# A change to a kernel

A Trainium2 kernel in raw Bass for eight cores. Each change is traced through the code before it is run; then its result is given, and at the end why.

## The inputs

From the reference program:

~~~python
kernel_name = 'mk_seq_preln_d1_jaxref_2048_523892'
def setup_inputs(seed: int = 0):
    np.random.seed(seed)
    _w = jnp.asarray
    def _L0_attn_setup():
        import jax, jax.numpy as jnp
        import numpy as np
        DIM = 2048
        N_HEAD = 16
        HEAD_DIM = DIM // N_HEAD
        key = jax.random.key(seed)
        k1, k2, k3 = jax.random.split(key, 3)
        B, N = (8, 4096)
        x = jax.random.normal(k1, (B, N, DIM), dtype=jnp.float32)
        w_qkv = jax.random.normal(k2, (3 * DIM, DIM), dtype=jnp.float32) * DIM ** (-0.5)
        w_proj = jax.random.normal(k3, (DIM, DIM), dtype=jnp.float32) * DIM ** (-0.5)
        return {'x': x, 'w_qkv': w_qkv, 'w_proj': w_proj}
    _L0_attn_in = _L0_attn_setup()
    def _L0_ffn_setup():
        import jax, jax.numpy as jnp
        import numpy as np
        LHS_BITS = 8
        RHS_BITS = 8
        def fake_quant(x, bits, axes):
            qmax = 2.0 ** (bits - 1) - 1.0
            amax = jnp.max(jnp.abs(x), axis=axes, keepdims=True)
            scale = jnp.where(amax > 0, amax / qmax, jnp.ones_like(amax))
            q = jnp.clip(jnp.round(x / scale), -qmax, qmax) * scale
            return x + jax.lax.stop_gradient(q - x)
        key = jax.random.key(seed)
        k1, k2, k3 = jax.random.split(key, 3)
        B, S, D, F = (4, 2048, 2048, 2048)
        x = jax.random.normal(k1, (B, S, D), dtype=jnp.float32)
        kernel = jax.random.normal(k2, (D, F), dtype=jnp.float32) * (1.0 / np.sqrt(D))
        bias = jax.random.normal(k3, (F,), dtype=jnp.float32) * 0.02
        return {'x': x, 'kernel': kernel, 'bias': bias}
    _L0_ffn_in = _L0_ffn_setup()
    _d = {
        "L0_attn_x": _L0_attn_in["x"],
        "L0_attn_w_qkv": _L0_attn_in["w_qkv"],
        "L0_attn_w_proj": _L0_attn_in["w_proj"],
        "L0_ffn_kernel": _L0_ffn_in["kernel"],
        "L0_ffn_bias": _L0_ffn_in["bias"],
    }
    _x0 = _d["L0_attn_x"]
    _d["L0_attn_x"] = jax.random.normal(jax.random.fold_in(jax.random.key(seed), 1), (1, 8192, 2048), dtype=_x0.dtype)
    del _x0
    return _d
~~~

## The kernel

This version passes the check below.

~~~python
import numpy as np
import ml_dtypes
import concourse.bass as bass
import concourse.mybir as mybir
from concourse.bass_utils import run_bass_kernel_spmd
BF = ml_dtypes.bfloat16
F32 = mybir.dt.float32
BF16 = mybir.dt.bfloat16
AF = mybir.ActivationFunctionType
ALU = mybir.AluOpType
AX = mybir.AxisListType
NL, D, H, HD, E = 1024, 2048, 16, 128, 6144
NT, NC, NE, NG = 8, 16, 48, 32
SCALE = float(HD) ** -0.5
EPS = 1e-5
GUARD = 1e-30
Q = 1.0 / 127.0
MAGIC = 12582912.0
NW = 6
HEADE = 4
TAILE = NW
PREP0, PREPN = 4, 4
JOBS = ([(e, 0) for e in range(HEADE)] + [(e, 1) for e in range(HEADE)]
        + [(e, h) for e in range(HEADE, NE - TAILE) for h in range(2)]
        + [(e, 0) for e in range(NE - TAILE, NE)]
        + [(e, 1) for e in range(NE - TAILE, NE)])
NJ = len(JOBS)
JIDX = {jb: j for j, jb in enumerate(JOBS)}
NQ = NJ - TAILE
P0 = TAILE
Y0 = P0 + 32
NS = Y0 + 32
YORD = ([(k, u) for u in range(4) for k in range(2)]
        + [(k, u) for k in range(2, NT) for u in range(4)])
YIDX = {ku: y for y, ku in enumerate(YORD)}
L0, LP = P0 + 5, 6
WP_WITH = {20: (0, 0), 23: (0, 1), 26: (1, 0), 29: (1, 1), 41: (0, 2), 42: (0, 3),
           43: (1, 2), 44: (1, 3), 45: (2, 0), 46: (2, 1), 47: (2, 2)}
SLOTB = (0, 1, 5)
def _qbank(j):
    if j >= NQ:
        return SLOTB[(j - NQ) % 3]
    return j % 5 if j < NQ - 10 else j % 3
QBANK = [_qbank(j) for j in range(NJ)]
QPREV = [max([i for i in range(j) if QBANK[i] == QBANK[j]], default=None)
         for j in range(NJ)]
def build_program():
    nc = bass.Bass("TRN2", target_bir_lowering=False)
    d_xatt = nc.dram_tensor("x_att", [NL, D], F32, kind="ExternalInput").ap()
    d_xres = nc.dram_tensor("x_res", [NL, D], F32, kind="ExternalInput").ap()
    d_wqkv = nc.dram_tensor("wqkv", [128 * NE, D], F32, kind="ExternalInput").ap()
    d_wp = nc.dram_tensor("wp", [512, 8192], F32, kind="ExternalInput").ap()
    d_wk = nc.dram_tensor("wk", [D, D], F32, kind="ExternalInput").ap()
    d_bias = nc.dram_tensor("bias", [1, D], F32, kind="ExternalInput").ap()
    d_ident = nc.dram_tensor("ident", [128, 128], BF16, kind="ExternalInput").ap()
    d_neg = nc.dram_tensor("neg", [128, 128], BF16, kind="ExternalInput").ap()
    d_out = nc.dram_tensor("out", [NL, D], F32, kind="ExternalOutput").ap()
    d_kq = nc.dram_tensor("kq_spill", [512, 8192], BF16).ap()
    d_bq = nc.dram_tensor("bq_spill", [1, D], F32).ap()
    BASE = 16640
    def A(name, shape, dt, offset):
        return nc.alloc_sbuf_tensor_at(name, shape, dt, offset=BASE + offset)
    aT = A("aT", [128, 16384], BF16, offset=0)
    qT = A("qT", [128, 16384], BF16, offset=32768)
    kT = A("kT", [128, 16384], BF16, offset=65536)
    vT = A("vT", [128, 16384], BF16, offset=98304)
    wpq = [A(f"wpq{u}", [128, 8192], BF16,
             offset=131072 + 16384 * u) for u in range(4)]
    wqb = [A(f"wqb{i}", [128, 2048], BF16, offset=180224 + 4096 * i)
           for i in range(NW)]
    Ebuf = [A(f"Ebuf{i}", [128, 512], BF16, offset=204800 + 1024 * i)
            for i in range(2)]
    aTT = [A(f"aTT{i}", [128, 512], BF16, offset=206848 + 1024 * i)
           for i in range(2)]
    ident = A("ident", [128, 128], BF16, offset=210944)
    neg = A("neg", [128, 128], BF16, offset=211200)
    cols = A("cols", [128, 312], F32, offset=211456)
    xbuf = [A(f"xbuf{t}", [128, 2048], F32,
              offset=(131072 + 8192 * t) if t < 6 else (65536 + 8192 * (t - 6)))
            for t in range(NT)]
    abuf = [A(f"abuf{i}", [128, 2048], BF16, offset=81920 + 4096 * i)
            for i in range(4)]
    wkf = [A(f"wkf{i}", [128, 2048], F32, offset=163840 + 8192 * i)
           for i in range(2)]
    kqr = [A(f"kqr{i}", [128, 2048], BF16, offset=155648 + 4096 * i)
           for i in range(2)]
    wkz = A("wkz", [128, 2048], F32, offset=139264)
    bia = A("bia", [128, 2048], F32, offset=65536)
    kM = A("kM", [128, 128], F32, offset=204800)
    kMT = A("kMT", [128, 128], F32, offset=205312)
    kE = A("kE", [128, 256], F32, offset=205824)
    kRow = [A(f"kRow{i}", [128, 256], F32, offset=206848 + 2048 * i)
            for i in range(2)]
    kSm = A("kSm", [128, 32], F32, offset=207872)
    sT = qT
    xqT = A("xqT", [128, 16384], BF16, offset=32768)
    xr = A("xr", [128, 16384], F32, offset=65536)
    kq = [A(f"kq{u}", [128, 8192], BF16,
            offset=16384 if u == 0 else 131072 + 16384 * (u - 1))
          for u in range(4)]
    V8 = [A(f"V8{i}", [128, 2048], BF16, offset=4096 * i) for i in range(2)]
    zb = A("zb", [128, 2048], F32, offset=8192)
    qx = A("qx", [128, 2048], BF16, offset=196608)
    bqb = A("bqb", [128, 2048], F32, offset=0)
    tt = [A(f"tt{i}", [128, 2048], F32,
            offset=180224 + 8192 * i if i < 2 else 200704) for i in range(3)]
    def cc(i, n=1):
        return cols[:, i:i + n]
    C_BN = [0, 24]
    C_BN2 = [48, 72]
    C_MV = [96 + 2 * t for t in range(8)]
    C_RS = [112 + t for t in range(8)]
    C_NB = [120 + t for t in range(8)]
    C_KA, C_KS, C_KR = 128, 129, 130
    C_NM = [164, 168]
    C_DEN = [180, 184]
    C_RD = [188, 192]
    C_MV2 = [196 + 2 * t for t in range(8)]
    C_NMU = [212 + t for t in range(8)]
    C_RS2 = [220 + t for t in range(8)]
    C_AM = [228 + t for t in range(8)]
    C_SC = [287 + t for t in range(8)]
    C_RR = [244 + t for t in range(8)]
    C_SX = [252 + t for t in range(8)]
    C_YM = [260, 262]
    C_SY = [268 + t for t in range(8)]
    C_RY = [276 + t for t in range(8)]
    C_EPS = 284
    C_NMG = 286
    pF = [nc.alloc_psum_tensor(f"pF{i}", [128, 512], F32) for i in range(6)]
    pH = [nc.alloc_psum_tensor(f"pH{i}", [128, 1024], BF16) for i in range(2)]
    sems, cnt = {}, {}
    def S_(name):
        if name not in sems:
            sems[name] = nc.semaphore(name).__enter__()
            cnt[name] = 0
        return sems[name]
    def inc(instr, name, k=1):
        h = S_(name)
        instr.then_inc(h, k)
        cnt[name] += k
        return (name, cnt[name])
    def wt(eng, handle):
        eng.wait_ge(S_(handle[0]), handle[1])
    def xr_half(b, h):
        c0 = 8192 * h + 1024 * b
        return xr[:, c0:c0 + 1024]
    def xr_quarter(b, u):
        c0 = 8192 * (u // 2) + 1024 * b + 512 * (u % 2)
        return xr[:, c0:c0 + 512]
    def xr_tile(b):
        return xr.rearrange("p (h b c) -> p b h c", h=2, b=8)[:, b, :, :]
    def halves(tile):
        return tile.rearrange("p (h c) -> p h c", h=2)
    def qkv_dst(e, h):
        T = (qT, kT, vT)[e // 16]
        return T.rearrange("p (x i t) -> p i x t", x=128, i=16, t=8)[
            :, e % 16, 64 * h:64 * h + 64, :]
    def qkv_src(j):
        return pF[QBANK[j]][:, :].rearrange("p (x t) -> p x t", x=64, t=8)
    def at_dst(t, hb):
        n0 = 128 * (t % 4)
        return aT.rearrange("p (h c n) -> p h c n", h=2, c=NC)[
            :, t // 4, 8 * hb:8 * hb + 8, n0:n0 + 128]
    def wait_job_evac(eng, j):
        if j % 2 == 0:
            eng.wait_ge(S_("qEvV"), j // 2 + 1)
        else:
            eng.wait_ge(S_("qEvS"), j // 2 + 1)
    with nc.Block() as blk:
        @blk.sync
        def _(sync):
            for t in range(NT):
                inc(sync.dma_start(xbuf[t][:, :],
                                   d_xatt[128 * t:128 * (t + 1), :]),
                    f"xL{t}", 16)
                if t == 0:
                    inc(sync.dma_start(ident[:, :], d_ident[:, :]), "cL", 16)
            inc(sync.dma_start(neg[:, :], d_neg[:, :]), "cN", 16)
            sync.wait_ge(S_("qMM"), 4)
            inc(sync.dma_start(wkf[0][:, :], d_wk[0:128, :]), "kL0", 16)
            inc(sync.dma_start(wkf[1][:, :], d_wk[128:256, :]), "kL1", 16)
            sync.wait_ge(S_("qMM"), 5)
            inc(sync.dma_start(bia[:, :], d_bias.partition_broadcast(128)),
                "bL", 16)
            sync.wait_ge(S_("bQ"), 1)
            inc(sync.dma_start(d_bq[:, :], bia[0:1, :]), "bSt", 16)
            for ft in range(NC):
                sync.wait_ge(S_("kZ"), ft + 1)
                if ft + 2 < NC:
                    inc(sync.dma_start(
                        wkf[ft % 2][:, :],
                        d_wk[128 * (ft + 2):128 * (ft + 3), :]),
                        f"kL{ft % 2}", 16)
                u, f4 = ft // 4, ft % 4
                sync.wait_ge(S_("kQ"), ft + 1)
                inc(sync.dma_start(
                    d_kq[128 * u:128 * (u + 1), 2048 * f4:2048 * (f4 + 1)],
                    kqr[ft % 2][:, :]), f"kSp{ft % 2}", 16)
            def v_transpose(b):
                if b == 0:
                    sync.wait_ge(S_("qEvV"), NQ // 2)
                    sync.wait_ge(S_("qEvS"), NQ // 2)
                elif b == 4:
                    sync.wait_ge(S_("qEvV"), NJ // 2)
                    sync.wait_ge(S_("qEvS"), NJ // 2)
                if b >= 2:
                    sync.wait_ge(S_("tO"), 4 * b - 4)
                inc(sync.dma_start_transpose(
                    V8[b % 2].rearrange("p (c n) -> p c n", c=NC),
                    vT[:, 2048 * b:2048 * (b + 1)]), f"vT{b}", 16)
            def l_transpose(b):
                sync.wait_ge(S_("lQ"), 2 * b + 2)
                inc(sync.dma_start_transpose(
                    xqT[:, 2048 * b:2048 * (b + 1)].rearrange(
                        "p (c n) -> p c n", c=NC), qx[:, :]), f"lT{b}", 16)
            def kq_load(u):
                if u == 0:
                    sync.wait_ge(S_("kSp0"), 128)
                    sync.wait_ge(S_("kSp1"), 128)
                    sync.wait_ge(S_("qMM"), NJ)
                else:
                    sync.wait_ge(S_("pMM"), 28 + u)
                inc(sync.dma_start(kq[u][:, :], d_kq[128 * u:128 * (u + 1), :]),
                    f"kqL{u}", 16)
            def out_store(k):
                sync.wait_ge(S_("yR"), k + 1)
                inc(sync.dma_start(
                    d_out[128 * k:128 * (k + 1), :].rearrange(
                        "p (h c) -> p h c", h=2), xr_tile(k)), "oS", 16)
            for b in range(5):
                v_transpose(b)
            kq_load(0)
            l_transpose(0)
            v_transpose(5)
            v_transpose(6)
            l_transpose(1)
            v_transpose(7)
            l_transpose(2)
            sync.wait_ge(S_("tO"), NG)
            sync.wait_ge(S_("bSt"), 16)
            inc(sync.dma_start(bqb[:, :], d_bq.partition_broadcast(128)),
                "bqL", 16)
            kq_load(1)
            l_transpose(3)
            kq_load(2)
            kq_load(3)
            l_transpose(4)
            out_store(0)
            l_transpose(5)
            out_store(1)
            l_transpose(6)
            out_store(2)
            out_store(3)
            l_transpose(7)
            for k in range(4, NT - 1):
                out_store(k)
            k = NT - 1
            for i, u in enumerate((3, 0, 2, 1)):
                sync.wait_ge(S_("yRq"), i + 1)
                inc(sync.dma_start(
                    d_out[128 * k:128 * (k + 1), 512 * u:512 * (u + 1)],
                    xr_quarter(k, u)), "oS", 16)
            sync.wait_ge(S_("oS"), 16 * (NT + 3))
        @blk.gpsimd
        def _(g):
            def wq_load(e):
                inc(g.dma_start(wqb[e % NW][:, :],
                                d_wqkv[128 * e:128 * (e + 1), :]),
                    f"wL{e % NW}", 16)
            def wp_load(u, i):
                inc(g.dma_start(wpq[u][:, 2048 * i:2048 * (i + 1)],
                                d_wp[128 * u:128 * (u + 1),
                                     2048 * i:2048 * (i + 1)]),
                    f"wpL{u}", 16)
            for e in range(NE):
                if e < 5:
                    g.wait_ge(S_(f"xL{e + 2 if e else 1}"), 16)
                if e >= NW:
                    g.wait_ge(S_("qMM"), JIDX[(e - NW, 1)] + 1)
                wq_load(e)
                if e == 41:
                    g.wait_ge(S_("kSp0"), 128)
                    g.wait_ge(S_("kSp1"), 128)
                if e in WP_WITH:
                    wp_load(*WP_WITH[e])
            wp_load(2, 3)
            for i in range(4):
                g.wait_ge(S_("qMM"), JIDX[(NE - TAILE + i, 1)] + 1)
                wp_load(3, i)
        @blk.scalar
        def _(s):
            def norm(t):
                s.wait_ge(S_("aVar"), t + 1)
                h = inc(s.activation(cc(C_RS[t]), cc(C_MV[t] + 1), AF.Ln,
                                     bias=cc(C_EPS)), "sS")
                wt(s, h)
                h = inc(s.activation(cc(C_RS[t]), cc(C_RS[t]), AF.Exp,
                                     scale=-0.5), "sS")
                wt(s, h)
                s.wait_ge(S_("aMu"), t + 1)
                h = inc(s.mul(cc(C_NB[t]), cc(C_NB[t]), cc(C_RS[t])), "sS")
                wt(s, h)
                if t >= 4:
                    s.wait_ge(S_("aT"), 2 * (t - 3))
                inc(s.activation(abuf[t % 4][:, :], xbuf[t][:, :], AF.Identity,
                                 bias=cc(C_NB[t]), scale=cc(C_RS[t])), "aN")
            def at_evac(t):
                s.wait_ge(S_("aT"), 2 * t + 2)
                src = pH[1][:, :].rearrange("p (c n) -> p c n", c=8)
                inc(s.copy(at_dst(t, 1), src), "aEvS")
            def q_evac(j):
                e, h = JOBS[j]
                s.wait_ge(S_("qMM"), j + 1)
                if e == 16:
                    s.wait_ge(S_("bSt"), 16)
                if e < 16:
                    inc(s.activation(qkv_dst(e, h), qkv_src(j), AF.Copy,
                                     scale=SCALE), "qEvS")
                else:
                    inc(s.copy(qkv_dst(e, h), qkv_src(j)), "qEvS")
            def k_round(ft):
                s.wait_ge(S_("kSc"), ft + 1)
                if ft >= 1:
                    s.wait_ge(S_("kQ"), ft)
                inc(s.activation(wkz.rearrange("p (c n) -> p c n", c=NC),
                                 wkf[ft % 2].rearrange("p (n c) -> p c n", c=NC),
                                 AF.Copy, bias=MAGIC), "kZ")
            def exps(g):
                s.wait_ge(S_("vMx"), g + 1)
                if g >= 2:
                    s.wait_ge(S_("tA"), g - 1)
                for j in range(4):
                    cs = slice(128 * j, 128 * (j + 1))
                    i = s.activation(Ebuf[g % 2][:, cs], pF[3 + g % 2][:, cs],
                                     AF.Exp, bias=cc(C_NM[g % 2] + j),
                                     accum_out=cc(C_DEN[g % 2] + j))
                inc(i, "sEx")
            def xres_load(b):
                s.wait_ge(S_("tS"), 4 * b + 4)
                s.wait_ge(S_(f"vT{b}"), 16)
                inc(s.dma_start(
                    xr_tile(b), d_xres[128 * b:128 * (b + 1), :].rearrange(
                        "p (h c) -> p h c", h=2)), f"xrL{b}", 16)
            def att_evac(g):
                s.wait_ge(S_("tA"), g + 1)
                if g >= 2:
                    s.wait_ge(S_("tO"), g - 1)
                inc(s.copy(aTT[g % 2][:, :], pH[g % 2][:, 0:512]), "sAT")
            def st_evac(g):
                s.wait_ge(S_("tO"), g + 1)
                inc(s.copy(sT[:, 512 * g:512 * (g + 1)], pF[2][:, :]), "sSt")
            def l_center(b, h):
                cs = slice(1024 * h, 1024 * (h + 1))
                if h == 0:
                    s.wait_ge(S_("lMu"), b + 1)
                    if b >= 1:
                        s.wait_ge(S_("lQ"), 2 * b)
                inc(s.activation(zb[:, cs], xr_half(b, h), AF.Identity,
                                 bias=cc(C_NMU[b])), "lC")
            def l_rstd(b):
                h = inc(s.activation(cc(C_RS2[b]), cc(C_MV2[b] + 1), AF.Ln,
                                     bias=cc(C_EPS)), "sS")
                wt(s, h)
                inc(s.activation(cc(C_RS2[b]), cc(C_RS2[b]), AF.Exp,
                                 scale=-0.5), "lRs")
            def l_round(b, h):
                cs = slice(1024 * h, 1024 * (h + 1))
                if h == 0:
                    s.wait_ge(S_("lR"), b + 1)
                inc(s.activation(zb[:, cs], zb[:, cs], AF.Copy,
                                 bias=MAGIC, scale=cc(C_RR[b])), "lZ")
            def y_round(k):
                s.wait_ge(S_("yS"), k + 1)
                h = inc(s.activation(tt[k % 3][:, :], tt[k % 3][:, :], AF.Copy,
                                     bias=MAGIC, scale=cc(C_RY[k])), "sS")
                wt(s, h)
                inc(s.activation(tt[k % 3][:, :], tt[k % 3][:, :], AF.Relu,
                                 bias=cc(C_NMG)), "yZ")
            s.wait_ge(S_("vNmg"), 1)
            s.wait_ge(S_("aVar0"), 1)
            inc(s.activation(cc(C_EPS + 1), cc(C_EPS), AF.Ln), "sS")
            norm(0)
            norm(1)
            at_evac(0)
            norm(2)
            at_evac(1)
            norm(3)
            at_evac(3)
            norm(4)
            norm(5)
            at_evac(4)
            q_evac(1)
            norm(6)
            at_evac(5)
            norm(7)
            at_evac(6)
            at_evac(7)
            for j in range(3, NQ):
                if j % 2 == 1:
                    q_evac(j)
                ft, ph = (j - PREP0) // PREPN, (j - PREP0) % PREPN
                if ph == 3 and 0 <= ft < NC:
                    k_round(ft)
            for sl in range(NS + 2):
                if sl >= 3 and sl - 3 < NG:
                    st_evac(sl - 3)
                if 1 <= sl <= TAILE and (NQ + sl - 1) % 2 == 1:
                    q_evac(NQ + sl - 1)
                if sl < NG:
                    exps(sl)
                if sl < NG and sl % 4 == 3:
                    xres_load(sl // 4)
                if 1 <= sl and sl - 1 < NG:
                    att_evac(sl - 1)
                b, r = (sl - L0) // LP, (sl - L0) % LP
                if 0 <= b < NT:
                    if r < 2:
                        l_center(b, r)
                    if r == 0:
                        l_rstd(b)
                    if 3 <= r < 5:
                        l_round(b, r - 3)
                r = sl - Y0 - 5
                if r in (3, 4):
                    y_round(r - 3)
                if r >= 8 and r % 4 == 0 and r // 4 < NT - 1:
                    y_round(r // 4)
            k = NT - 1
            s.wait_ge(S_("yS"), NT)
            for u in range(2):
                cs = slice(512 * u, 512 * (u + 1))
                h = inc(s.activation(tt[k % 3][:, cs], tt[k % 3][:, cs], AF.Copy,
                                     bias=MAGIC, scale=cc(C_RY[k])), "sS")
                wt(s, h)
                inc(s.activation(tt[k % 3][:, cs], tt[k % 3][:, cs], AF.Relu,
                                 bias=cc(C_NMG)), "yQ")
        @blk.vector
        def _(v):
            def stats(t):
                v.wait_ge(S_(f"xL{t}"), 16)
                c0 = C_BN[t % 2]
                for q4 in range(4):
                    h = inc(v.bn_stats(cc(c0 + 6 * q4, 6),
                                       xbuf[t][:, 512 * q4:512 * (q4 + 1)]),
                            "vS")
                wt(v, h)
                h = inc(v.bn_aggr(cc(C_MV[t], 2), cc(c0, 24)), "aVar")
                wt(v, h)
                inc(v.tensor_scalar(cc(C_NB[t]), cc(C_MV[t]), -1.0, None,
                                    ALU.mult), "aMu")
            def at_evac(t, both=False):
                v.wait_ge(S_("aT"), 2 * t + 1)
                src = pH[0][:, :].rearrange("p (c n) -> p c n", c=8)
                inc(v.tensor_copy(at_dst(t, 0), src), "aEvV")
                if both:
                    v.wait_ge(S_("aT"), 2 * t + 2)
                    src = pH[1][:, :].rearrange("p (c n) -> p c n", c=8)
                    inc(v.tensor_copy(at_dst(t, 1), src), "aEvS")
            def q_evac(j):
                e, h = JOBS[j]
                v.wait_ge(S_("qMM"), j + 1)
                if e == 16:
                    v.wait_ge(S_("bSt"), 16)
                if e < 16:
                    inc(v.tensor_scalar(qkv_dst(e, h), qkv_src(j), SCALE, None,
                                        ALU.mult), "qEvV")
                else:
                    inc(v.tensor_copy(qkv_dst(e, h), qkv_src(j)), "qEvV")
            def scale_of(amax, sc, rc, name):
                h = inc(v.tensor_scalar(sc, amax, Q, GUARD, ALU.mult, ALU.max),
                        "vS")
                wt(v, h)
                return inc(v.reciprocal(rc, sc), name)
            def bias_quant():
                v.wait_ge(S_("bL"), 16)
                h = inc(v.reduce_max(cc(C_KA), bia[:, :], AX.X,
                                     apply_absolute_value=True), "vS")
                wt(v, h)
                h = scale_of(cc(C_KA), cc(C_KS), cc(C_KR), "vS")
                wt(v, h)
                h = inc(v.tensor_scalar(bia[:, :], bia[:, :],
                                        cc(C_KR), MAGIC, ALU.mult, ALU.add),
                        "vS")
                wt(v, h)
                inc(v.tensor_scalar(bia[:, :], bia[:, :], MAGIC,
                                    cc(C_KS), ALU.subtract, ALU.mult), "bQ")
            def k_scale(ft):
                v.wait_ge(S_(f"kL{ft % 2}"), 16 * (ft // 2 + 1))
                w3 = wkf[ft % 2].rearrange("p (n c) -> p n c", c=NC)
                h = inc(v.reduce_max(kM[:, :], w3, AX.X,
                                     apply_absolute_value=True), "vS")
                wt(v, h)
                h = inc(v.transpose(kMT[:, :], kM[:, :]), "vS")
                wt(v, h)
                h = inc(v.tensor_reduce(
                    kSm[:, 0:4], kMT.rearrange("p (j n) -> p j n", j=4), AX.X,
                    ALU.max), "vS")
                wt(v, h)
                for q in range(1, 4):
                    h = inc(v.tensor_copy(kSm[0:32, 4 * q:4 * q + 4],
                                          kSm[32 * q:32 * q + 32, 0:4]), "vS")
                wt(v, h)
                h = inc(v.tensor_reduce(
                    kSm[0:32, 16:20],
                    kSm[0:32, 0:16].rearrange("p (q j) -> p j q", q=4), AX.X,
                    ALU.max), "vS")
                wt(v, h)
                h = inc(v.tensor_scalar(kSm[0:32, 20:24], kSm[0:32, 16:20], Q,
                                        GUARD, ALU.mult, ALU.max), "vS")
                wt(v, h)
                h = inc(v.reciprocal(kSm[0:32, 24:28], kSm[0:32, 20:24]), "vS")
                wt(v, h)
                for q in range(1, 4):
                    h = inc(v.tensor_copy(kSm[32 * q:32 * q + 32, 20:28],
                                          kSm[0:32, 20:28]), "vS")
                wt(v, h)
                h = inc(v.tensor_copy(
                    kE.rearrange("p (j n) -> p j n", j=8),
                    kSm[:, 20:28].unsqueeze(2).broadcast_to([128, 8, 32])),
                    "vS")
                wt(v, h)
                return inc(v.transpose(kRow[ft % 2][:, :], kE[:, :]), "vS")
            def k_mult(ft, h):
                wt(v, h)
                w3 = wkf[ft % 2].rearrange("p (n c) -> p n c", c=NC)
                rb = kRow[ft % 2][:, 128:256].unsqueeze(2).broadcast_to([128, 128, NC])
                inc(v.tensor_tensor(w3, w3, rb, ALU.mult), "kSc")
            def k_quant(ft):
                v.wait_ge(S_("kZ"), ft + 1)
                if ft >= 2:
                    v.wait_ge(S_(f"kSp{ft % 2}"), 16 * (ft // 2))
                inc(v.scalar_tensor_tensor(
                    kqr[ft % 2].rearrange("p (c n) -> p c n", c=NC),
                    wkz.rearrange("p (c n) -> p c n", c=NC), MAGIC,
                    kRow[ft % 2][:, 0:128].unsqueeze(1).broadcast_to([128, NC, 128]),
                    ALU.subtract, ALU.mult), "kQ")
            def row_max(g):
                v.wait_ge(S_("tS"), g + 1)
                inc(v.tensor_reduce(
                    cc(C_NM[g % 2], 4),
                    pF[3 + g % 2].rearrange("p (j n) -> p j n", j=4), AX.X,
                    ALU.max, negate=True), "vMx")
            def a_norm(g):
                v.wait_ge(S_("sEx"), g + 1)
                h = inc(v.reciprocal(cc(C_RD[g % 2], 4), cc(C_DEN[g % 2], 4)),
                        "vS")
                wt(v, h)
                e3 = Ebuf[g % 2].rearrange("p (j n) -> p j n", j=4)
                rb = cc(C_RD[g % 2], 4).unsqueeze(2).broadcast_to([128, 4, 128])
                inc(v.tensor_tensor(e3, e3, rb, ALU.mult), "vNm")
            def p_evac(b, u):
                v.wait_ge(S_("pMM"), 4 * b + u + 1)
                if u == 0:
                    v.wait_ge(S_(f"xrL{b}"), 16)
                xq4 = xr_quarter(b, u)
                h = inc(v.tensor_tensor(xq4, pF[SLOTB[(P0 + 4 * b + u) % 3]][:, :], xq4,
                                        ALU.add), "pEv")
                wt(v, h)
                return inc(v.bn_stats(cc(C_BN2[b % 2] + 6 * u, 6), xq4), "vS")
            def l_mean(b, h):
                wt(v, h)
                h = inc(v.bn_aggr(cc(C_MV2[b], 2), cc(C_BN2[b % 2], 24)), "vS")
                wt(v, h)
                inc(v.tensor_scalar(cc(C_NMU[b]), cc(C_MV2[b]), -1.0, None,
                                    ALU.mult), "lMu")
            def l_max(b, h):
                cs = slice(1024 * h, 1024 * (h + 1))
                v.wait_ge(S_("lC"), 2 * b + h + 1)
                return inc(v.reduce_max(cc(C_AM[b] + 8 * h), zb[:, cs], AX.X,
                                        apply_absolute_value=True), "vS")
            def l_scale(b, h0, h1):
                wt(v, h0)
                wt(v, h1)
                h = inc(v.tensor_tensor(cc(C_AM[b]), cc(C_AM[b]),
                                        cc(C_AM[b] + 8), ALU.max), "vS")
                wt(v, h)
                scale_of(cc(C_AM[b]), cc(C_SC[b]), cc(C_RR[b]), "lR")
                v.wait_ge(S_("lRs"), b + 1)
                inc(v.tensor_tensor(cc(C_SX[b]), cc(C_SC[b]), cc(C_RS2[b]),
                                    ALU.mult), "lSx")
            def l_quant(b, h):
                cs = slice(1024 * h, 1024 * (h + 1))
                v.wait_ge(S_("lZ"), 2 * b + h + 1)
                if b >= 1 and h == 0:
                    v.wait_ge(S_(f"lT{b - 1}"), 16)
                inc(v.tensor_scalar(qx[:, cs], zb[:, cs], MAGIC, None,
                                    ALU.subtract), "lQ")
            def y_evac(k, u):
                y = YIDX[(k, u)]
                v.wait_ge(S_("yMM"), y + 1)
                if u == 0:
                    v.wait_ge(S_("lSx"), k + 1)
                if k == 0 and u == 0:
                    v.wait_ge(S_("bqL"), 16)
                cs = slice(512 * u, 512 * (u + 1))
                return inc(v.scalar_tensor_tensor(
                    tt[k % 3][:, cs], pF[y % 4][:, :], cc(C_SX[k]),
                    bqb[:, cs], ALU.mult, ALU.add), "yEv")
            def y_scale(k, h):
                wt(v, h)
                h = inc(v.reduce_max(cc(C_YM[k % 2]), tt[k % 3][:, :], AX.X),
                        "vS")
                wt(v, h)
                scale_of(cc(C_YM[k % 2]), cc(C_SY[k]), cc(C_RY[k]), "yS")
            def y_add(k):
                v.wait_ge(S_("yZ"), k + 1)
                inc(v.scalar_tensor_tensor(xr_tile(k), halves(tt[k % 3]),
                                           cc(C_SY[k]), xr_tile(k), ALU.mult,
                                           ALU.add), "yR")
            inc(v.memset(cc(C_EPS), EPS), "aVar0")
            inc(v.memset(cc(C_NMG), -MAGIC), "vNmg")
            inc(v.memset(aTT[0][:, 0:128], 0.0), "vZ")
            stats(0)
            stats(1)
            at_evac(0)
            stats(2)
            at_evac(1)
            stats(3)
            at_evac(2, both=True)
            stats(4)
            at_evac(3)
            stats(5)
            q_evac(0)
            at_evac(4)
            stats(6)
            stats(7)
            at_evac(5)
            q_evac(2)
            at_evac(6)
            at_evac(7)
            for j in range(4, NQ):
                if j % 2 == 0:
                    q_evac(j)
                if j == 6:
                    bias_quant()
                ft, ph = (j - PREP0) // PREPN, (j - PREP0) % PREPN
                if ph == 0 and 0 <= ft < NC:
                    h_ks = k_scale(ft)
                if ph == 1 and 1 <= ft <= NC:
                    k_quant(ft - 1)
                if ph == 2 and 0 <= ft < NC:
                    k_mult(ft, h_ks)
            for sl in range(NS + 1):
                if sl < NG:
                    row_max(sl)
                f = sl - 1
                if 0 <= f < TAILE and (NQ + f) % 2 == 0:
                    q_evac(NQ + f)
                if P0 <= f < Y0:
                    b, u = (f - P0) // 4, (f - P0) % 4
                    h_bn = p_evac(b, u)
                    if u == 3:
                        l_mean(b, h_bn)
                if Y0 <= f < NS - 1:
                    k, u = YORD[f - Y0]
                    h_ev = y_evac(k, u)
                    if u == 3 and k < NT - 1:
                        y_scale(k, h_ev)
                    if k == NT - 1 and u >= 1:
                        if u == 1:
                            wt(v, h_ev)
                            h_y0 = inc(v.reduce_max(
                                cc(C_YM[k % 2] + 1), tt[k % 3][:, 0:1024], AX.X),
                                "vS")
                        if u == 2:
                            wt(v, h_ev)
                            h_y1 = inc(v.reduce_max(
                                cc(C_YM[k % 2] + 2), tt[k % 3][:, 1024:1536],
                                AX.X), "vS")
                if sl < NG:
                    a_norm(sl)
                b, r = (sl - L0) // LP, (sl - L0) % LP
                if 0 <= b < NT:
                    if r == 1:
                        h_l0 = l_max(b, 0)
                    elif r == 2:
                        l_scale(b, h_l0, l_max(b, 1))
                    elif r >= 4:
                        l_quant(b, r - 4)
                r = sl - Y0 - 7
                if r in (3, 4):
                    y_add(r - 3)
                if r >= 8 and r % 4 == 0 and r // 4 < NT - 2:
                    y_add(r // 4)
                if sl == NS - 2:
                    y_add(NT - 2)
            k = NT - 1
            for h2 in range(2):
                v.wait_ge(S_("yMM"), 4 * NT + h2)
                cs = slice(1536 + 256 * h2, 1792 + 256 * h2)
                h_ev = inc(v.scalar_tensor_tensor(
                    tt[k % 3][:, cs], pF[3 + h2][:, 0:256], cc(C_SX[k]),
                    bqb[:, cs], ALU.mult, ALU.add), "yEv")
                wt(v, h_ev)
                h_y2 = inc(v.reduce_max(cc(C_YM[k % 2] + 3 + h2),
                                        tt[k % 3][:, cs], AX.X), "vS")
            wt(v, h_y2)
            h = inc(v.reduce_max(cc(C_YM[k % 2]), cc(C_YM[k % 2] + 1, 4), AX.X),
                    "vS")
            wt(v, h)
            wt(v, scale_of(cc(C_YM[k % 2]), cc(C_SY[k]), cc(C_RY[k]), "yS"))
            for u in (3, 0, 2, 1):
                cs = slice(512 * u, 512 * (u + 1))
                tu = tt[k % 3][:, cs]
                if u >= 2:
                    h = inc(v.tensor_scalar(tu, tu, cc(C_RY[k]), MAGIC, ALU.mult,
                                            ALU.add), "vS")
                    wt(v, h)
                    h = inc(v.tensor_scalar(tu, tu, MAGIC, MAGIC, ALU.max,
                                            ALU.subtract), "vS")
                    wt(v, h)
                else:
                    v.wait_ge(S_("yQ"), u + 1)
                xq4 = xr_quarter(k, u)
                inc(v.scalar_tensor_tensor(xq4, tu, cc(C_SY[k]), xq4, ALU.mult,
                                           ALU.add), "yRq")
        @blk.tensor
        def _(tn):
            def a_transpose(t):
                tn.wait_ge(S_("aN"), t + 1)
                for hb in range(2):
                    if t >= 1:
                        tn.wait_ge(S_("aEvV" if hb == 0 else "aEvS"), t)
                    for j in range(8):
                        c = 8 * hb + j
                        tr = tn.transpose(pH[hb][:, 128 * j:128 * (j + 1)],
                                          abuf[t % 4][:, 128 * c:128 * (c + 1)],
                                          ident[:, :])
                    inc(tr, "aT")
            def q_part(j, c0, c1):
                e, h = JOBS[j]
                if c0 == 0:
                    if h == 0:
                        tn.wait_ge(S_(f"wL{e % NW}"), 16 * (e // NW + 1))
                    if QPREV[j] is not None:
                        wait_job_evac(tn, QPREV[j])
                for c in range(c0, c1):
                    mm = tn.matmul(pF[QBANK[j]][:, :],
                                   wqb[e % NW][:, 128 * c:128 * (c + 1)],
                                   aT[:, 8192 * h + 512 * c:
                                      8192 * h + 512 * (c + 1)],
                                   start=(c == 0), stop=(c == NC - 1))
                if c1 == NC:
                    inc(mm, "qMM")
            def q_tiles(j, t0, t1, a=0, b=NC):
                e, h = JOBS[j]
                tn.wait_ge(S_(f"wL{e % NW}"), 16)
                if t0 == 0 and QPREV[j] is not None:
                    wait_job_evac(tn, QPREV[j])
                tn.wait_ge(S_("aEvV"), 4 * h + t1)
                tn.wait_ge(S_("aEvS"), 4 * h + t1)
                for c in range(a, b):
                    c0 = 8192 * h + 512 * c
                    mm = tn.matmul(pF[QBANK[j]][:, 128 * t0:128 * t1],
                                   wqb[e % NW][:, 128 * c:128 * (c + 1)],
                                   aT[:, c0 + 128 * t0:c0 + 128 * t1],
                                   start=(c == 0), stop=(c == NC - 1))
                if t1 == 4 and b == NC:
                    inc(mm, "qMM")
            def scores(g):
                if g == 0:
                    tn.wait_ge(S_("cN"), 16)
                if g == 0:
                    tn.wait_ge(S_("qEvV"), NQ // 2)
                    tn.wait_ge(S_("qEvS"), NQ // 2)
                if g == 16:
                    tn.wait_ge(S_("qEvV"), NJ // 2)
                    tn.wait_ge(S_("qEvS"), NJ // 2)
                if g >= 2:
                    tn.wait_ge(S_("sEx"), g - 1)
                for j in range(4):
                    out = pF[3 + g % 2][:, 128 * j:128 * (j + 1)]
                    c0 = 512 * g + 128 * j
                    tn.matmul(out, ident[:, :], neg[:, :], start=True, stop=False)
                    mm = tn.matmul(out, qT[:, c0:c0 + 128], kT[:, c0:c0 + 128],
                                   start=False, stop=True)
                inc(mm, "tS")
            def a_transp(g):
                tn.wait_ge(S_("vNm"), g + 1)
                if g >= 2:
                    tn.wait_ge(S_("sAT"), g - 1)
                for j in range(4):
                    tr = tn.transpose(pH[g % 2][:, 128 * j:128 * (j + 1)],
                                      Ebuf[g % 2][:, 128 * j:128 * (j + 1)],
                                      ident[:, :])
                inc(tr, "tA")
            def av(g):
                tn.wait_ge(S_("sAT"), g + 1)
                if g % 4 == 0:
                    tn.wait_ge(S_(f"vT{g // 4}"), 16)
                if g >= 1:
                    tn.wait_ge(S_("sSt"), g)
                for j in range(4):
                    cs = slice(128 * j, 128 * (j + 1))
                    c0 = 512 * (g % 4) + 128 * j
                    mm = tn.matmul(pF[2][:, cs],
                                   V8[(g // 4) % 2][:, c0:c0 + 128],
                                   aTT[g % 2][:, cs], start=True, stop=True)
                inc(mm, "tO")
            def p_part(b, u, c0, c1):
                f = P0 + 4 * b + u
                if c0 == 0:
                    if u == 0:
                        tn.wait_ge(S_("sSt"), 4 * b + 3)
                    if b == 0:
                        tn.wait_ge(S_(f"wpL{u}"), 64)
                    if f - 3 < P0:
                        wait_job_evac(tn, NQ + f - 3)
                    else:
                        tn.wait_ge(S_("pEv"), f - 3 - P0 + 1)
                for m in range(c0, c1):
                    if u == 0 and m == 12:
                        tn.wait_ge(S_("sSt"), 4 * b + 4)
                    mm = tn.matmul(pF[SLOTB[f % 3]][:, :],
                                   sT[:, 2048 * b + 128 * m:
                                      2048 * b + 128 * (m + 1)],
                                   wpq[u][:, 512 * m:512 * (m + 1)],
                                   start=(m == 0), stop=(m == NC - 1))
                if c1 == NC:
                    inc(mm, "pMM")
            def y_part(k, u, c0, c1):
                y = YIDX[(k, u)]
                if c0 == 0:
                    if u == 0:
                        tn.wait_ge(S_(f"lT{k}"), 16)
                    if k == 0:
                        tn.wait_ge(S_(f"kqL{u}"), 16)
                    if y == 0:
                        tn.wait_ge(S_("pEv"), 32)
                        tn.wait_ge(S_("sSt"), NG)
                        tn.wait_ge(S_("sEx"), NG)
                    if y >= 4:
                        tn.wait_ge(S_("yEv"), y - 3)
                w = kq[u].rearrange("p (f c n) -> p c f n", f=4, c=NC, n=128)
                for c in range(c0, c1):
                    mm = tn.matmul(pF[y % 4][:, :],
                                   xqT[:, 2048 * k + 128 * c:
                                       2048 * k + 128 * (c + 1)],
                                   w[:, c, :, :],
                                   start=(c == 0), stop=(c == NC - 1))
                if c1 == NC:
                    inc(mm, "yMM")
            def y_last():
                k, u = NT - 1, 3
                w = kq[u].rearrange("p (f c n) -> p c f n", f=4, c=NC, n=128)
                for h in range(2):
                    if h == 0:
                        tn.wait_ge(S_("yEv"), 4 * NT - 4)
                    else:
                        tn.wait_ge(S_("sEx"), NG)
                    for c in range(NC):
                        mm = tn.matmul(pF[3 + h][:, 0:256],
                                       xqT[:, 2048 * k + 128 * c:
                                           2048 * k + 128 * (c + 1)],
                                       w[:, c, 2 * h:2 * h + 2, :],
                                       start=(c == 0), stop=(c == NC - 1))
                    inc(mm, "yMM")
            def warm(n):
                for i in range(n):
                    tn.matmul(pF[5][:, 0:128], aTT[0][:, 0:128],
                              aTT[0][:, 0:128], start=True, stop=True)
            tn.wait_ge(S_("vZ"), 1)
            warm(144)
            tn.wait_ge(S_("cL"), 16)
            for t in range(3):
                a_transpose(t)
                warm(32 if t < 2 else 12)
            q_tiles(0, 0, 3, 0, 12)
            a_transpose(3)
            q_tiles(0, 0, 3, 12, NC)
            q_tiles(0, 3, 4)
            for j in range(1, 4):
                q_part(j, 0, NC)
                a_transpose(3 + j)
            a_transpose(7)
            q_tiles(4, 0, 3)
            q_tiles(4, 3, 4)
            for j in range(5, NQ):
                q_part(j, 0, NC)
            for sl in range(NS):
                if sl < NG:
                    scores(sl)
                for half in range(2):
                    c0, c1 = 8 * half, 8 * half + 8
                    if sl < P0:
                        q_part(NQ + sl, c0, c1)
                    elif sl < Y0:
                        p_part((sl - P0) // 4, (sl - P0) % 4, c0, c1)
                    elif sl < NS - 1:
                        y_part(*YORD[sl - Y0], c0, c1)
                    elif half == 0:
                        y_last()
                    if half == 0 and 1 <= sl <= NG:
                        a_transp(sl - 1)
                    if half == 1 and 2 <= sl <= NG + 1:
                        av(sl - 2)
    return nc
_CACHE = {}
def _host_inputs(L0_attn_x, L0_attn_w_qkv, L0_attn_w_proj, L0_ffn_kernel,
                 L0_ffn_bias):
    x = np.ascontiguousarray(np.asarray(L0_attn_x, dtype=np.float32)[0])
    Wqkv = np.asarray(L0_attn_w_qkv, dtype=np.float32)
    Wqkv = np.ascontiguousarray(
        Wqkv.reshape(NE, 128, NC, 128).transpose(0, 3, 2, 1)).reshape(128 * NE, D)
    Wp = np.asarray(L0_attn_w_proj, dtype=np.float32).reshape(4, 512, NC, 128)
    Wp = np.ascontiguousarray(Wp.transpose(0, 3, 2, 1)).reshape(512, 8192)
    Wk = np.asarray(L0_ffn_kernel, dtype=np.float32).reshape(NC, 128, NC, 128)
    Wk = np.ascontiguousarray(Wk.transpose(2, 1, 3, 0)).reshape(D, D)
    biasr = np.ascontiguousarray(
        np.asarray(L0_ffn_bias, dtype=np.float32).reshape(1, D))
    ident = np.eye(128, dtype=np.float32).astype(BF)
    m = np.full((128, 128), -1e30, dtype=np.float32)
    for t in range(8):
        m[t::8, t::8] = 0.0
    neg = m.astype(BF)
    a8 = np.arange(8)
    a16 = np.arange(16)
    toks = (128 * a8[:, None, None] + a16[None, :, None]
            + 16 * a8[None, None, :]).reshape(-1)
    in_maps, rows_all = [], []
    for k in range(8):
        rows = (a16[None, :, None] * 512 + 64 * k + 8 * a8[:, None, None]
                + a8[None, None, :]).reshape(-1)
        rows_all.append(rows)
        in_maps.append({
            "x_att": np.ascontiguousarray(x[1024 * k + toks]),
            "x_res": np.ascontiguousarray(x[rows]),
            "wqkv": Wqkv, "wp": Wp, "wk": Wk, "bias": biasr,
            "ident": ident, "neg": neg,
        })
    return in_maps, rows_all
def kernel(L0_attn_x, L0_attn_w_qkv, L0_attn_w_proj, L0_ffn_kernel, L0_ffn_bias):
    in_maps, rows_all = _host_inputs(L0_attn_x, L0_attn_w_qkv, L0_attn_w_proj,
                                     L0_ffn_kernel, L0_ffn_bias)
    if "p" not in _CACHE:
        _CACHE["p"] = build_program()
    res = run_bass_kernel_spmd(_CACHE["p"], in_maps, core_ids=list(range(8)))
    out = np.empty((1, 8192, 2048), dtype=np.float32)
    for k in range(8):
        out[0, rows_all[k]] = res.results[k]["out"]
    return out
~~~

## The check

Each version is built for the chip and then run in the instruction-level simulator with its race detector on. The run must end, and the outputs must be finite and agree with the reference within bounds. A version can fail by a data race, a semaphore race, a deadlock, NaN or inf, wrong values, a read of memory that it has not written, or a refusal by the build. The simulator fills memory that was never written with NaN and refuses most reads of bytes that still belong to an earlier tile.

## Change 1, to the kernel above

~~~diff
--- before.py
+++ after.py
@@ -275,7 +275,7 @@
                     f"wpL{u}", 16)
             for e in range(NE):
                 if e < 5:
-                    g.wait_ge(S_(f"xL{e + 2 if e else 1}"), 16)
+                    g.wait_ge(S_(f"xL{(1, 2, 3, 4, 6)[e]}"), 16)
                 if e >= NW:
                     g.wait_ge(S_("qMM"), JIDX[(e - NW, 1)] + 1)
                 wq_load(e)
@@ -385,17 +385,11 @@
             at_evac(0)
             norm(2)
             at_evac(1)
-            norm(3)
-            at_evac(3)
-            norm(4)
-            norm(5)
-            at_evac(4)
-            q_evac(1)
-            norm(6)
-            at_evac(5)
-            norm(7)
-            at_evac(6)
-            at_evac(7)
+            for t in range(3, NT):
+                norm(t)
+                at_evac(t)
+                if t == 4:
+                    q_evac(1)
             for j in range(3, NQ):
                 if j % 2 == 1:
                     q_evac(j)
@@ -620,13 +614,13 @@
             at_evac(2, both=True)
             stats(4)
             at_evac(3)
-            stats(5)
             q_evac(0)
             at_evac(4)
+            stats(5)
+            q_evac(2)
             stats(6)
+            at_evac(5)
             stats(7)
-            at_evac(5)
-            q_evac(2)
             at_evac(6)
             at_evac(7)
             for j in range(4, NQ):
@@ -870,13 +864,16 @@
             a_transpose(3)
             q_tiles(0, 0, 3, 12, NC)
             q_tiles(0, 3, 4)
-            for j in range(1, 4):
-                q_part(j, 0, NC)
-                a_transpose(3 + j)
-            a_transpose(7)
-            q_tiles(4, 0, 3)
-            q_tiles(4, 3, 4)
-            for j in range(5, NQ):
+            q_part(1, 0, NC)
+            a_transpose(4)
+            q_part(2, 0, NC)
+            q_part(3, 0, NC)
+            for t in range(4):
+                for e in range(HEADE):
+                    q_tiles(HEADE + e, t, t + 1)
+                    if e == 1 and t < 3:
+                        a_transpose(5 + t)
+            for j in range(2 * HEADE, NQ):
                 q_part(j, 0, NC)
             for sl in range(NS):
                 if sl < NG:
~~~

### Trace

1. The diff, hunk by hunk.
   - GpSimd: the guards before `wq_load(0..4)` go from xL1, xL3, xL4, xL5, xL6 to xL1, xL2, xL3, xL4, xL6. No wait on `xL5` remains on this queue.
   - Scalar: `norm(t)`, `at_evac(t)` alternate for t = 3..7, with `q_evac(1)` after `at_evac(4)`. This touches abuf, aT, pH[1], `aN`, `aEvS`, `qEvS`.
   - Vector: `stats(5)` moves behind `q_evac(0)` and `at_evac(4)`; `q_evac(2)` and `at_evac(5)` move earlier. This touches xbuf, pH[0], pF, `aVar`, `aEvV`, `qEvV`.
   - Tensor: jobs 1, 2 and 3 run with only `a_transpose(4)` among them. Jobs 4..7 become one-tile `q_tiles` pieces over four tiles, with `a_transpose(5..7)` after e == 1 of t = 0, 1, 2. `q_part` resumes at j = 8.

2. Jobs and banks. HEADE is 4, so `JOBS[4..7]` are (0,1), (1,1), (2,1), (3,1). QBANK is j % 5, giving banks 4, 0, 1, 2. QPREV is None, 0, 1, 2. Does interleaving four jobs break accumulation through `start=(c == 0)`? For one (job, t), all sixteen c values run before another matmul enters that bank. The next tile's start clears the bank's bits but not its data, as the Trainium skill's PSUM page states, and earlier columns are never accumulated again. This closes: every column group is finished before its bank sees another start.

3. Counting `qMM`. In `q_tiles`, `if t1 == 4 and b == NC` fires only at t = 3, in order e = 0..3. The counts 5, 6, 7, 8 therefore belong to jobs 4, 5, 6, 7, as `JIDX` expects. The weight load e = 6 waits for `JIDX[(0,1)] + 1` = 5, when job 4 has finished wqb[0]; e = 9 waits for 8, when job 7 has finished wqb[3]. The literal 16 in `wL{e % NW}` is met by the first load, and the second cannot be issued until those jobs end. The counts close.

4. Is there a cycle?
   - `a_transpose(4)` needs aN ≥ 5 and both evacuation counts ≥ 4. Scalar gives `norm(4)` after `at_evac(3)`, whose transpose came earlier on the tensor queue.
   - `q_tiles(4,0,1)` needs aEvV and aEvS ≥ 5. Vector reaches `at_evac(4)` after `q_evac(0)` (qMM ≥ 1); Scalar reaches it after `norm(4)`.
   - `q_tiles(5,0,1)` needs qEvV ≥ 1, given by `q_evac(0)`.
   - `a_transpose(5)` needs aN ≥ 6. `norm(5)` follows `q_evac(1)` (qMM ≥ 2, already reachable) and needs `stats(5)`, which follows `at_evac(4)`.
   - Jobs 6 and 7 need qEvS ≥ 1 and qEvV ≥ 2, given by `q_evac(1)` and `q_evac(2)`; the latter needs only qMM ≥ 3.
   - At t = 1, aEvV ≥ 6 comes from `at_evac(5)`, behind `stats(6)`, which waits only on xL6. At t = 2, `at_evac(6)` follows `stats(7)`, which waits only on xL7.
   - At t = 3, aEvV ≥ 8 and aEvS ≥ 8 come from `at_evac(7)`, after `a_transpose(7)` in t = 2.

   Every wait has an earlier supplier, so no cycle is found.

5. abuf reuse. `norm(5)` writes abuf[1] after aT ≥ 4, when transpose 1 is complete. `norm(7)` writes abuf[3] after aT ≥ 8, when transpose 3 is complete. pH reuse is guarded by `aEvV` and `aEvS` ≥ t. Vector's `at_evac(2, both=True)` still supplies the third `aEvS`, before `a_transpose(3)` can run. These close.

6. Several buffers alias xbuf, and their loads are gated by `qMM`, whose position against the transposes has moved. The offsets are:
   - xbuf[4]: 131072 + 32768 = 163840, the same as wkf[0].
   - xbuf[5]: 172032, the same as wkf[1], 8192 bytes each.
   - xbuf[6]: 65536, the same as bia.

   Sync writes them with `sync.wait_ge(S_("qMM"), 4)`, then `dma_start(wkf[0]...)` and `dma_start(wkf[1]...)`, then `sync.wait_ge(S_("qMM"), 5)` and the bia load.

7. Does qMM ≥ 4 still order the readers of xbuf[4] and xbuf[5] first? In the old order, job 3 stood behind `a_transpose(5)`, which waits aN ≥ 6. The fourth `qMM` therefore implied that `norm(5)`, and `stats(5)` before it, had finished with xbuf[5].
   In the new order the tensor queue is job 1, `a_transpose(4)`, job 2, job 3. Matmuls complete in program order, so qMM = 4 implies aN ≥ 5 only. That covers xbuf[4] and wkf[0], but not xbuf[5].

8. Could another chain order `norm(5)` before qMM = 4? Jobs 2 and 3 wait only for wL2 and wL3, since QPREV is None for both. Those loads now wait for xL3 and xL4.
   Scalar's `norm(5)` stands after `at_evac(4)` and `q_evac(1)`; nothing on the tensor queue up to job 3 waits for either. Vector's `stats(5)` stands after `at_evac(4)`; job 3 waits for no `aEvV` count of 5. The first tensor wait that needs `norm(5)` is `a_transpose(5)`, after job 3.
   Sync's queue has waited on no `xL5` either, and the wq_load change removed the indirect one. The `xL5` DMA write into xbuf[5] is therefore unordered with the `kL1` DMA write to the same bytes. The Trainium skill's DMA page says that the same queue does not order two DMAs; only the completion semaphore does.

9. The conflict in bytes: `inc(sync.dma_start(wkf[1][:, :], d_wk[128:256, :]), "kL1", 16)` writes 172032..180224. `v.bn_stats(..., xbuf[5]...)` and `s.activation(abuf[1], xbuf[5], ...)` read the same range, with no semaphore path between them. On an unlucky schedule token tile 5 would be normalised from quantiser weights. On a lucky one the values survive, but the accesses stay unordered, which the race detector looks for.

10. The bia load on xbuf[6]: qMM = 5 is job 4's t = 3 piece, after `a_transpose(7)` with aN ≥ 8. `norm(6)` and `stats(6)` are done by then, so this closes. The wpq loads start at e = 20, far past all norms, so xbuf[0..5] are free by then. The k_scale chain reads wkf only after kL0 and kL1.

11. Weighing. Bank use, counts and progress all hold. The one fault is that moving `a_transpose(5)` behind job 3 takes away the ordering which `qMM >= 4` gave to the wkf[1] load over xbuf[5]. The missing edge exists on every schedule, while wrong values would depend on timing. The forecast is a data race on SBUF bytes 172032..180224 (relative to BASE).

Verdict before the run: it fails with a data race (chance of passing: 4 in 100).

### Result

The version failed with a data race.

~~~text
RaceCondition: Single-core race (core 0)
WRITE(wkf1_77) without proper synchronization with prior op READ(xbuf5_69) which is Activation instruction #30, but this WRITE is only synchronized with Activation instructions through #24. The current op is SDMA packets on HWDGE queue of SP (qSPDynamicHW) engines 0,1,2,3,4,5,6,7,8,9,10,11,12,13,14,15 (#11 on engine 0).
Prior Instruction I-443 : ACT Activation out=[dt.bfloat16@abuf1_73_set:[[2048, 128], [1, 2048]]] in=[dt.float32@xbuf5_69_set:[[2048, 128], [1, 2048]], dt.float32@cols_63_set+125:[[312, 128], [1, 1]], dt.float32@cols_63_set+117:[[312, 128], [1, 1]], 0] func=ActivationFunctionType.Identity  update:S[aN]++1
Current Instruction I-117 :  SP DMACopy out=[dt.float32@wkf1_77_set:[[2048, 128], [1, 2048]]] in=[dt.float32@wk_set+262144:[[2048, 128], [1, 2048]]] queue=qSPDynamicHW mode=Copy oob_is_err=True cce_op=AluOpType.bypass single_packet=False ant_dge_precooked=True  update:S[kL1]+=16
~~~

## Trying a fix

Steps 7 to 9 found this: the message's WRITE(wkf1_77) is the `kL1` load, and READ(xbuf5_69), Activation #30, writing abuf1, is `norm(5)`. Sync needs an edge from that read; waiting for `aN` 6 before this load supplies it and keeps the new tensor order.

~~~diff
--- before.py
+++ after.py
@@ -180,4 +180,5 @@
             sync.wait_ge(S_("qMM"), 4)
             inc(sync.dma_start(wkf[0][:, :], d_wk[0:128, :]), "kL0", 16)
+            sync.wait_ge(S_("aN"), 6)
             inc(sync.dma_start(wkf[1][:, :], d_wk[128:256, :]), "kL1", 16)
             sync.wait_ge(S_("qMM"), 5)
~~~

The sixth `aN` comes from `norm(5)`, which waited for `aVar` and so for `stats(5)` and the `xL5` load; all users of xbuf[5] precede the write. Later `aN` increments follow the counted ones on Scalar. Nothing before `norm(5)` needs `kL1` or the bias, so the wait adds no cycle. The wkf[0] and bia loads keep their orderings through `a_transpose(4)` and `a_transpose(7)`. A second hidden fault is the remaining risk, and looks small. Chance of passing: 93 in 100.

The patched version passed the check.

The run confirms that `aN` ≥ 6 before the `wkf[1]` load removes the reported race and that no second fault shows; the patched version was not run on a chip. It cures the fault with no more order than needed. The change stays whole, and only an overlap of this load with `norm(5)` goes, which was never safe. Moving `a_transpose(5)` back before job 3 would also supply the edge, but would undo part of the reordering.

## Why change 1 failed

The deciding rule, from the message, is that an overwrite must be synchronised with the earlier read of the same bytes. In the first kernel job 3 stood behind `a_transpose(5)`, which waits `aN` ≥ 6; that protected these lines.

A chip would be exposed as well: the Trainium skill's architecture page calls unsynchronised concurrent access to the same memory a real hazard. Whether a given chip run goes wrong depends on timing; not run.

The trace in hindsight. The forecast before the first run was right. Step 7 decided it, and it holds: "qMM = 4 implies aN ≥ 5 only". The result confirms the pair of the `wkf[1]` write and the `norm(5)` read from step 9. It does not separately report the `bn_stats` read or the `xL5` against `kL1` writes of steps 8 and 9. By the code both are unordered in the failing version. The patched version has neither, since `aN` ≥ 6 includes `stats(5)`, which waits for `xL5`.

To carry over. When transposes and matmul jobs are reordered, check each buffer that aliases a retired input: recount what a bare job count such as `qMM` ≥ 4 still implies about the last readers and writers of those bytes.
